# A change to a kernel

A Trainium2 kernel in raw Bass. Each change is traced through the code before it is run; then its result is given, and at the end why.

## The inputs

From the reference program:

~~~python
kernel_name = 'mk_adj_resnorm_d2_adj_r2_01cb90'
~~~

The reference program's inputs, by name, type and shape:

~~~text
x: float32 [128, 128, 128]
adj: float32 [128, 128]
L0_gnn_W1: float32 [256, 128]
L0_gnn_b1: float32 [256]
L0_gnn_g1: float32 [256]
L0_gnn_be1: float32 [256]
L0_gnn_W2: float32 [128, 256]
L0_gnn_b2: float32 [128]
L0_gnn_g2: float32 [128]
L0_gnn_be2: float32 [128]
L1_gnn_Wg0: float32 [128, 128]
L1_gnn_bg0: float32 [128]
L1_gnn_Wg1: float32 [128, 128]
L1_gnn_bg1: float32 [128]
L1_gnn_Wih: float32 [4, 512, 128]
L1_gnn_Whh: float32 [4, 512, 128]
L1_gnn_bih: float32 [4, 512]
L1_gnn_bhh: float32 [4, 512]
~~~

## The kernel

This version passes the check below. Parts that the changes do not touch are left out, as marked.

~~~python
from contextlib import ExitStack
from dataclasses import dataclass
import numpy as np
import concourse.bass as bass
from concourse import mybir
ALU = mybir.AluOpType
ACT = mybir.ActivationFunctionType
AX_X = mybir.AxisListType.X
F32 = mybir.dt.float32
F16 = mybir.dt.float16
P = 128
BANK = 512
CB = BANK // P
GB = 2 * CB
EPS = 1e-5
W_SCALE = 16.0
I, F, G, O = range(4)
T_TILE = 16
@dataclass(frozen=True)
class Unit:
    p: int
    tile: int
    s: int
    @property
    def first(self):
        return self.s == 0
    @property
    def last(self):
        return self.s == self.p - 1
    @property
    def windows(self):
        return min(CB, P // self.p - CB * self.tile)
    @property
    def cols(self):
        return BANK if self.p == 1 else self.windows * P
    @property
    def gates(self):
        return (G, I, O) if self.first else (G, I, F, O)
    def times(self):
        t0 = self.p * CB * self.tile + self.s
        return slice(t0, t0 + self.p * (self.windows - 1) + 1, self.p)
def sources(u):
    if u.p == 3:
        return [Unit(2, min(12 * u.tile + 11, 125) // 8, 1)]
    if u.p == 4:
        return [Unit(2, (16 * u.tile + 15) // 8, 1), Unit(3, min((16 * u.tile + 15) // 12, 10), 2)]
    return []
def late_units():
    at = {}
    for tile in range(16):
        for s in range(2):
            at[Unit(2, tile, s)] = 4.0 * (2 * tile + 2.5 * s)
    for tile in range(11):
        for s in range(3):
            at[Unit(3, tile, s)] = 25.0 + 6.0 * (3 * tile + s)
    for tile in range(8):
        for s in range(4):
            at[Unit(4, tile, s)] = 80.0 + 9.06 * (4 * tile + s) if tile < 4 else 1000.0 + 10 * s + tile
    waiting, order = sorted(at, key=lambda u: (at[u], u.p, u.tile)), []
    while waiting:
        done = set(order)
        for u in waiting:
            needs = sources(u) + ([] if u.first else [Unit(u.p, u.tile, u.s - 1)])
            if all(v in done for v in needs):
                break
        waiting.remove(u)
        order.append(u)
    return order
N_EARLY = 2 * 16
UNITS = [Unit(1, n, 0) for n in range(N_EARLY)] + late_units()
NUMBER = {u: n for n, u in enumerate(UNITS)}
GATE0 = [sum(len(u.gates) for u in UNITS[:n]) for n in range(len(UNITS) + 1)]
PART0 = [sum(not u.first for u in UNITS[:n]) for n in range(len(UNITS) + 1)]
EARLY_RING, LATE_RING = 3, 6
def gate_bank(q):
    return q % EARLY_RING if q < GATE0[N_EARLY] else (q - GATE0[N_EARLY]) % LATE_RING
def ln_slots():
    turns, adds, moments, scalings = {}, {}, {}, {}
    end = len(UNITS) - 1
    def put(table, n, piece):
        table.setdefault(min(n, end), []).append(piece)
    wanted = []
    for tile in range(P // T_TILE):
        ready = max(NUMBER[v] for v in sources(Unit(4, tile, 0))) + 1
        wanted.append((max(ready, NUMBER[Unit(4, tile, 0)]), tile, range(0, 3)))
        wanted.append((NUMBER[Unit(4, tile, 3)] + 1, tile, range(3, 4)))
    free = 0
    for at, tile, rows in sorted(wanted, key=lambda w: w[:2]):
        for r in rows:
            at = free = max(at, free)
            put(turns, at, (tile, r))
            put(adds, at + 1, (tile, r))
            free += 1
        put(moments, at + 1, (tile, rows.start))
        for r in rows:
            put(scalings, at + 3 + (r - rows.start), (tile, r))
    return turns, adds, moments, scalings
TURNS, ADDS, MOMENTS, SCALINGS = ln_slots()
def in_order(table):
    return [piece for n in sorted(table) for piece in table[n]]
TURN_ORDER, ADD_ORDER, MOMENT_ORDER, SCALING_ORDER = (
    in_order(t) for t in (TURNS, ADDS, MOMENTS, SCALINGS))
assert TURN_ORDER == ADD_ORDER
def moment_rows(piece):
    return range(0, 3) if piece[1] == 0 else range(3, 4)
def moment_of(tile, r):
    return MOMENT_ORDER.index((tile, 0 if r < 3 else 3))
def resnorm_gnn_kernel(nc, x, adj, W1, b1, g1, be1, W2, b2, g2, be2,
                       Wg0, bg0, Wg1, bg1, Wih, Whh, bih, bhh, out):
    B = x.shape[0]
    H1 = W1.shape[0] // P
    CHUNKS = B // CB
    GROUPS = B // GB
    GCOLS = GB * P
    PERIODS = Wih.shape[0]
    NG = 4 * PERIODS
    TILES = P // T_TILE
    assert x.shape[1:] == (P, P) and H1 == 2 and B == P and GROUPS == 16 and PERIODS == 4
    x_rows = x.rearrange("b n d -> n b d")
    x1_dram = nc.dram_tensor("x1_scratch", [B, P, P], F32, kind="Internal").ap()
    x1_rows = x1_dram.rearrange("b n d -> n b d")
    with ExitStack() as ctx:
        def sb(name, shape, dt=F32):
            return ctx.enter_context(nc.sbuf_tensor(name, shape, dt))
        def sem(name):
            return ctx.enter_context(nc.semaphore(name))
# ... lines 127 to 129 left out
        minus_half = sb("minus_half", [P, 16])
# ... lines 131 to 155 left out
        hist = store[:, 1, :].bitcast(F16).rearrange("p (s t b) -> p s t b", s=2, b=B)
        slots = store[:, 0, :].rearrange("p (k n) -> p k n", n=GCOLS)
# ... lines 158 to 161 left out
        res = [ring[:, k, :].rearrange("p (b n) -> p b n", b=GB) for k in range(4)]
# ... lines 163 to 166 left out
        def z_slot(g):
            return slots[:, g, :].rearrange("p (b n) -> p b n", b=GB)
        def gnn16(g):
            return slots[:, g, :].bitcast(F16).rearrange("p (s h n) -> p s h n", s=2, h=2)
        CELLS = {2: 3, 3: 3, 4: 4}
        cell_bufs, hid_bufs = {}, {}
        for n, (p, k) in enumerate((p, k) for p, count in CELLS.items() for k in range(count)):
            cell_bufs[p, k] = slots[:, n // 2, n % 2 * BANK:(n % 2 + 1) * BANK]
# ... lines 175 to 186 left out
        N_CONSTS = 8
        W_JOBS = (2 * NG - 4) // 4
        ln_stats = sb("ln_stats", [P, GB, 6])
        ln_mv = sb("ln_mv", [P, 2, 5, GB])
        end_stats = sb("end_stats", [P, 2, 4, CB, 6])
        end_mv = sb("end_mv", [P, 4, 5, 4 * CB])
        ps = ctx.enter_context(nc.psum_tensor("ps", [P, 8, BANK], F32))
        U0, Z, H0, U1, GNN = (3, 4), (5, 6), (7, 3), (4, 5), (6, 7)
        TURN = 6
# ... lines 196 to 209 left out
        z_ready, z_turned, y_ready, y_stats, ln_var, ln_step, ln_rstd, x1_ready = (
            sem(n) for n in ("z_ready", "z_turned", "y_ready", "y_stats", "ln_var", "ln_step", "ln_rstd",
                             "x1_ready"))
# ... lines 213 to 215 left out
        gnn_summed, gnn_hi_done, gnn_lo_done = sem("gnn_summed"), sem("gnn_hi_done"), sem("gnn_lo_done")
        gate_summed, gate_done, cell_part, cell_done, tanh_done, hid_done, hi_done, lo_done = (
            sem(n) for n in ("gate_summed", "gate_done", "cell_part", "cell_done", "tanh_done", "hid_done",
                             "hi_done", "lo_done"))
# ... lines 220 to 224 left out
        def split_weights(job):
            if job < PERIODS:
                return wih[:, :, job * BANK:(job + 1) * BANK]
            return whh[:, :, (job - PERIODS) * BANK:(job - PERIODS + 1) * BANK]
        def wait(eng, semaphore, count):
            if not isinstance(count, int) or count > 0:
                eng.wait_ge(semaphore, count)
        def chunks_by_four(eng, body):
            for c in range(4):
                body(c, c)
            with eng.Fori(1, CHUNKS // 4) as k:
                for q in range(4):
                    body(k * 4 + q, q)
        def columns(buffer, u):
            if u.p == 1:
                return buffer[:, 0:BANK].rearrange("k (t b) -> k t b", b=CB)
            return buffer[:, 0:u.cols].rearrange("k (w b) -> k w b", b=B)
        def unit_input(u, part):
            if u.p == 1:
                return gnn16(u.tile // 2)[:, part, u.tile % 2, :].rearrange("k (t b) -> k t b", b=CB)
            return hist[:, part, u.times(), :]
        def unit_output(u, part):
            if u.p == 1:
                return hist[:, part, :, u.tile * CB:(u.tile + 1) * CB]
            if u.last:
                return hist[:, part, u.times(), :]
            return columns(hid_bufs[u.p, u.tile % CELLS[u.p]][:, part, :], u)
        def unit_cell(n):
            u = UNITS[n]
            if u.p == 1:
                return acts[:, n % 2, G, :]
            return cell_bufs[u.p, u.tile % CELLS[u.p]][:, 0:u.cols]
        block = ctx.enter_context(nc.Block())
        @block.sync
        def _(sp):
            sp.dma_start(adj_n[:], adj).then_inc(ld_adj, 16)
            def load_x(c, slot):
                wait(sp, agg_summed, c - 3)
                sp.dma_start(x_in[:, slot, :].rearrange("p (b d) -> p b d", b=CB),
                             x_rows[:, bass.ds(c * CB, CB), :]).then_inc(x_loaded[slot], 16)
# ... lines 265 to 275 left out
            for k, v in enumerate((bg0, bg1)):
                sp.dma_start(bg_rows[:, k, :], v.rearrange("(a n) -> a n", a=1).broadcast_to([P, P]))\
                    .then_inc(ld_bg, 16)
            sp.dma_start(wg0_sb[:], Wg0).then_inc(ld_wg, 16)
            sp.dma_start(wg1_sb[:], Wg1).then_inc(ld_wg, 16)
            sp.dma_start(lstm_rows[:, 0:NG, :], Wih.rearrange("a (g p) d -> p (a g) d", p=P)).then_inc(ld_lstm, 16)
            sp.dma_start(lstm_rows[:, NG:2 * NG - 4, :],
                         Whh[1:PERIODS].rearrange("a (g p) d -> p (a g) d", p=P)).then_inc(ld_lstm, 16)
# ... lines 284 to 286 left out
            def load_residual(g):
                sp.dma_start(res[g % 4], x_rows[:, g * GB:(g + 1) * GB, :]).then_inc(res_loaded[g % 4], 16)
            def spill(g):
                sp.wait_ge(x1_ready, g + 1)
                sp.dma_start(x1_rows[:, g * GB:(g + 1) * GB, :], res[g % 4]).then_inc(x1_spilled[g % 4], 16)
            sp.wait_ge(chan_summed, H1 * CHUNKS)
            for g in range(4):
                load_residual(g)
            for g in range(GROUPS):
                spill(g)
                if 2 <= g < GROUPS - 2:
                    sp.wait_ge(x1_spilled[(g - 2) % 4], 16 * ((g - 2) // 4 + 1))
                    sp.wait_ge(u0_summed, 2 * (g - 1))
                    load_residual(g + 2)
            def load_x1(tile):
                sp.dma_start(x1_tile[tile % X1_RING], x1_dram[:, tile * T_TILE:(tile + 1) * T_TILE, :])\
                    .then_inc(x1_loaded[tile % X1_RING], 16)
# ... lines 304 to 325 left out
        def _(pool):
# ... lines 327 to 333 left out
            for m in (ident, ident16):
                nc.gpsimd.affine_select(out=m[:], in_=m[:], compare_op=ALU.not_equal, fill=1.0, base=0,
                                        pattern=[[-1, P]], channel_multiplier=1).then_inc(consts_done, 1)
            pool.wait_ge(prep_dve, DEG_STEP)
            nc.gpsimd.tensor_tensor(small[:, 4:5], small[:, 3:4], minus_half[:, 0:1], ALU.pow)\
                .then_inc(dinv_done, 1)
            for n, cols in enumerate((slice(0, H1), slice(H1, H1 + 1))):
                pool.wait_ge(bn_moments, H1 if n == 0 else H1 + 1)
                width = cols.stop - cols.start
                nc.gpsimd.tensor_scalar(bn_rstd[:, cols], mean_var[:, cols, 1], EPS, 1.0, ALU.add, ALU.mult)\
                    .then_inc(bn_rstd_done, 1)
                pool.wait_ge(bn_rstd_done, 2 * n + 1)
                nc.gpsimd.tensor_tensor(bn_rstd[:, cols], bn_rstd[:, cols], minus_half[:, 0:width], ALU.pow)\
                    .then_inc(bn_rstd_done, 1)
            for g in range(GROUPS):
                pool.wait_ge(ln_var, g + 1)
                nc.gpsimd.tensor_tensor(ln_mv[:, g % 2, 4, :], ln_mv[:, g % 2, 3, :], minus_half[:, 0:GB], ALU.pow)\
                    .then_inc(ln_rstd, 1)
            for n, piece in enumerate(MOMENT_ORDER):
                rows = moment_rows(piece)
                cols = slice(rows.start * CB, rows.stop * CB)
                pool.wait_ge(end_var, n + 1)
                nc.gpsimd.tensor_tensor(end_mv[:, piece[0] % 4, 4, cols], end_mv[:, piece[0] % 4, 3, cols],
                                        minus_half[:, 0:CB * len(rows)], ALU.pow).then_inc(end_rstd, 1)
        @block.tensor
        def _(pe):
# ... lines 360 to 363 left out
            for j in range(4):
                last = nc.tensor.transpose(ps[:, 3, j * P:(j + 1) * P], w12_rows[:, j, :], ident[:])
            last.then_inc(prep_pe, 1)
            pe.wait_ge(prep_dve, ADJT_STEP)
            nc.tensor.matmul(ps[:, 2, 0:P], ones[:], adjT[:], start=True, stop=True).then_inc(prep_pe, 1)
# ... lines 369 to 373 left out
            def aggregate(k, j):
                c, q = 4 * k + j, j % 4
                pe.wait_ge(x_loaded[q], 16 * (k + j // 4 + 1))
                wait(pe, agg_copied, c - 1)
                for b in range(CB):
                    last = nc.tensor.matmul(ps[:, q % 2, b * P:(b + 1) * P], x_in[:, q, b * P:(b + 1) * P],
                                            ahatT[:], start=True, stop=True)
                last.then_inc(agg_summed, 1)
            def channels(c, q):
                pe.wait_ge(agg_copied, c + 1)
                wait(pe, chan_stored, H1 * (c - 1))
                for h in range(H1):
                    nc.tensor.matmul(ps[:, 2 + 2 * (q % 2) + h, :], w1T[:, h, :], aggT[:, q % 2, :],
                                     start=True, stop=True).then_inc(chan_summed, 1)
# ... lines 388 to 400 left out
            for job in range(W_JOBS):
                wait(pe, w_lo_done, job - 1)
                for j in range(4):
                    last = nc.tensor.transpose(ps[:, 6 + job % 2, j * P:(j + 1) * P],
                                               lstm_rows[:, job * 4 + j, :], ident[:])
                last.then_inc(w_turned, 1)
            def second_layer(c, q):
                pe.wait_ge(relu_done, H1 * (c + 1))
                wait(pe, out_stored, c - 1)
                for h in range(H1):
                    last = nc.tensor.matmul(ps[:, q % 2, :], w2T[:, h, :], relu1[:, q % 2, h, :],
                                            start=(h == 0), stop=(h == H1 - 1))
                last.then_inc(out_summed, 1)
            chunks_by_four(pe, second_layer)
            def lstm_unit(n):
                u = UNITS[n]
                for v in sources(u):
                    pe.wait_ge(lo_done, NUMBER[v] + 1)
                if u.p == 1:
                    pe.wait_ge(gnn_lo_done, u.tile + 1)
                if u.p == 2 and u.first:
                    pe.wait_ge(lo_done, N_EARLY)
                late_ring = n >= N_EARLY
                for j, gate in enumerate(u.gates):
                    q = GATE0[n] + j
                    freed = q - (LATE_RING if q >= GATE0[N_EARLY] + LATE_RING else EARLY_RING) + 1
                    wait(pe, gate_done, freed)
                    acc = columns(ps[:, gate_bank(q), :], u)
                    col = (4 * (u.p - 1) + gate) * P
                    w_hi, w_lo = wih[:, 0, col:col + P], wih[:, 1, col:col + P]
                    x_hi, x_lo = unit_input(u, 0), unit_input(u, 1)
                    nc.tensor.matmul(acc, w_hi, x_hi, start=True, stop=False)
                    nc.tensor.matmul(acc, w_hi, x_lo, start=False, stop=False)
                    last = nc.tensor.matmul(acc, w_lo, x_hi, start=False, stop=u.first)
                    if not u.first:
                        before = Unit(u.p, u.tile, u.s - 1)
                        col -= 4 * P
                        w_hi, w_lo = whh[:, 0, col:col + P], whh[:, 1, col:col + P]
                        h_hi, h_lo = unit_output(before, 0), unit_output(before, 1)
                        if j == 0:
                            pe.wait_ge(hi_done, NUMBER[before] + 1)
                        nc.tensor.matmul(acc, w_hi, h_hi, start=False, stop=False)
                        nc.tensor.matmul(acc, w_lo, h_hi, start=False, stop=False)
                        if j == 0:
                            pe.wait_ge(lo_done, NUMBER[before] + 1)
                        last = nc.tensor.matmul(acc, w_hi, h_lo, start=False, stop=True)
                    last.then_inc(gate_summed, 1)
            def turn_z(g):
                pe.wait_ge(z_ready, g + 1)
                for h in range(2):
                    wait(pe, y_ready, 2 * (g - 1) + h + 1)
                    if h == 0:
                        wait(pe, u1_copied, 2 * (g - 2))
                    else:
                        wait(pe, gnn_lo_done, 2 * (g - 3) + 1)
                    for b in range(CB):
                        last = nc.tensor.transpose(ps[:, Z[h], b * P:(b + 1) * P], z_slot(g)[:, h * CB + b, :],
                                                   ident[:])
                    last.then_inc(z_turned, 1)
            def mix_u0(g):
                pe.wait_ge(x1_ready, g + 1)
                for h in range(2):
                    wait(pe, h0_copied if h == 0 else u1_copied, 2 * g if h == 0 else 2 * g - 1)
                    for b in range(CB):
                        last = nc.tensor.matmul(ps[:, U0[h], b * P:(b + 1) * P], res[g % 4][:, h * CB + b, :],
                                                adjT[:], start=True, stop=True)
                    last.then_inc(u0_summed, 1)
            def layer_h0(g):
                for h in range(2):
                    pe.wait_ge(u0_copied, 2 * g + h + 1)
                    if h == 0:
                        wait(pe, gnn_lo_done, 2 * g)
                    nc.tensor.matmul(ps[:, H0[h], :], bias_l[:, 0, :], bias_bt[:].rearrange("p b n -> p (b n)"),
                                     start=True, stop=False)
                    nc.tensor.matmul(ps[:, H0[h], :], wg0_sb[:], z_slot(g)[:, h * CB:(h + 1) * CB, :].rearrange(
                        "p b n -> p (b n)"), start=False, stop=True).then_inc(h0_summed, 1)
            def layer_u1(g):
                for h in range(2):
                    pe.wait_ge(h0_copied, 2 * g + h + 1)
                    if h == 1:
                        wait(pe, y_ready, 2 * min(g + 2, GROUPS - 1) + 1)
                    for b in range(CB):
                        last = nc.tensor.matmul(ps[:, U1[h], b * P:(b + 1) * P], h0T[:, h * CB + b, :],
                                                wg1_sb[:], start=True, stop=True)
                    last.then_inc(u1_summed, 1)
            def mix_gnn(g):
                for h in range(2):
                    pe.wait_ge(u1_copied, 2 * g + h + 1)
                    if h == 0:
                        wait(pe, y_ready, 2 * min(g + 2, GROUPS - 1) + 2)
                    nc.tensor.matmul(ps[:, GNN[h], :], bias_l[:, 1, :], bias_tb[:].rearrange("p n b -> p (n b)"),
                                     start=True, stop=False)
                    by_time = ps[:, GNN[h], :].rearrange("p (n b) -> p n b", b=CB)
                    for b in range(CB):
                        last = nc.tensor.matmul(by_time[:, :, b], u1[:, h * CB + b, :], adjT[:],
                                                start=False, stop=(b == CB - 1))
                    last.then_inc(gnn_summed, 1)
            def turn_h(tile, r):
# ... lines 499 to 501 left out
                else:
                    for v in sources(Unit(4, tile, 0)):
                        pe.wait_ge(lo_done, NUMBER[v] + 1)
                wait(pe, end_added, n - 1)
                for m in range(CB):
                    t = tile * T_TILE + 4 * m + r
                    acc = ps[:, TURN + n % 2, m * P:(m + 1) * P]
                    nc.tensor.matmul(acc, hist[:, 0, t, :], ident16[:], start=True, stop=False)
                    last = nc.tensor.matmul(acc, hist[:, 1, t, :], ident16[:], start=False, stop=True)
                last.then_inc(h_turned, 1)
            pe.wait_ge(w_lo_done, W_JOBS)
            pe.wait_ge(out_stored, CHUNKS)
            turn_z(0)
            turn_z(1)
            for g in range(GROUPS):
                if g >= 1:
                    lstm_unit(2 * g - 2)
                mix_u0(g)
                if g + 2 < GROUPS:
                    turn_z(g + 2)
                layer_h0(g)
                if g >= 1:
                    lstm_unit(2 * g - 1)
                layer_u1(g)
                mix_gnn(g)
            lstm_unit(N_EARLY - 2)
            lstm_unit(N_EARLY - 1)
            pe.wait_ge(u1_copied, 2 * GROUPS)
            pe.wait_ge(gnn_lo_done, 2 * GROUPS)
            for n in range(N_EARLY, len(UNITS)):
                lstm_unit(n)
                for tile, r in TURNS.get(n, ()):
                    turn_h(tile, r)
        @block.scalar
        def _(act):
            act.wait_ge(prep_dve, PREP_STEPS)
            def copy_agg(c, q):
                act.wait_ge(agg_summed, c + 1)
                wait(act, chan_summed, H1 * (c - 1))
                nc.scalar.activation(aggT[:, q % 2, :], ps[:, q % 2, :], ACT.Copy).then_inc(agg_copied, 1)
            def store_channels(c, q):
                for h in range(H1):
                    act.wait_ge(chan_summed, H1 * c + h + 1)
                    nc.scalar.activation(store[:, h, bass.ds(c * BANK, BANK)], ps[:, 2 + 2 * (q % 2) + h, :],
                                         ACT.Identity, bias=vec[:, VB1 + h:VB1 + h + 1])\
                        .then_inc(chan_stored, 1)
# ... lines 548 to 564 left out
            def relu_chunk(c, q):
                wait(act, out_summed, c - 1)
                for h in range(H1):
                    nc.scalar.activation(relu1[:, q % 2, h, :], store[:, h, bass.ds(c * BANK, BANK)], ACT.Relu,
                                         bias=bn_shift[:, h:h + 1], scale=bn_scale[:, h:h + 1])\
                        .then_inc(relu_done, 1)
            chunks_by_four(act, relu_chunk)
            act.wait_ge(bn_ready, 2)
            def gates(n):
                u = UNITS[n]
                for j, gate in enumerate(u.gates):
                    q = GATE0[n] + j
                    act.wait_ge(gate_summed, q + 1)
                    if j == 0:
                        wait(act, lo_done, n - 1)
                    row = 4 * (u.p - 1) + gate
                    nc.scalar.activation(acts[:, n % 2, gate, 0:u.cols], ps[:, gate_bank(q), 0:u.cols],
                                         ACT.Tanh if gate == G else ACT.Sigmoid,
                                         bias=gate_bias[:, row:row + 1], scale=1.0 / W_SCALE)\
                        .then_inc(gate_done, 1)
            def tanh_cell(n):
                act.wait_ge(cell_done, n + 1)
                nc.scalar.activation(tanh_c[:, n % 2, 0:UNITS[n].cols], unit_cell(n), ACT.Tanh)\
                    .then_inc(tanh_done, 1)
            def affine_z(g):
                z = slots[:, g, :]
                nc.scalar.activation(z, z, ACT.Identity, bias=bn_shift[:, H1:H1 + 1],
                                     scale=bn_scale[:, H1:H1 + 1]).then_inc(z_ready, 1)
            def copy_u0(g, h):
                act.wait_ge(u0_summed, 2 * g + h + 1)
                nc.scalar.activation(slots[:, g, h * BANK:(h + 1) * BANK], ps[:, U0[h], :], ACT.Copy)\
                    .then_inc(u0_copied, 1)
            def relu_h0(g, h):
                act.wait_ge(h0_summed, 2 * g + h + 1)
                nc.scalar.activation(h0T[:, h * CB:(h + 1) * CB, :].rearrange("p b n -> p (b n)"), ps[:, H0[h], :],
                                     ACT.Relu).then_inc(h0_copied, 1)
            def copy_u1(g, h):
                act.wait_ge(u1_summed, 2 * g + h + 1)
                nc.scalar.activation(u1[:, h * CB:(h + 1) * CB, :].rearrange("p b n -> p (b n)"), ps[:, U1[h], :],
                                     ACT.Copy).then_inc(u1_copied, 1)
            def gnn_hi(g, h):
                act.wait_ge(gnn_summed, 2 * g + h + 1)
                nc.scalar.activation(gnn16(g)[:, 0, h, :], ps[:, GNN[h], :], ACT.Relu).then_inc(gnn_hi_done, 1)
            for g in range(3):
                affine_z(g)
            for g in range(GROUPS):
                if g >= 1:
                    gates(2 * g - 2)
                copy_u0(g, 0)
                copy_u0(g, 1)
                if g >= 1:
                    tanh_cell(2 * g - 2)
                relu_h0(g, 0)
                relu_h0(g, 1)
                if g + 3 < GROUPS:
                    affine_z(g + 3)
                if g >= 1:
                    gates(2 * g - 1)
                copy_u1(g, 0)
                if g >= 1:
                    tanh_cell(2 * g - 1)
                copy_u1(g, 1)
                gnn_hi(g, 0)
                gnn_hi(g, 1)
            for n in range(N_EARLY - 2, len(UNITS)):
                gates(n)
                tanh_cell(n)
        @block.vector
        def _(dve):
            steps = [0]
            def link(instruction):
                instruction.then_inc(prep_dve, 1)
                steps[0] += 1
                dve.wait_ge(prep_dve, steps[0])
# ... lines 639 to 684 left out
            def channel_stats(c, q):
                for h in range(H1):
                    dve.wait_ge(chan_stored, H1 * c + h + 1)
                    nc.vector.bn_stats(st1[:, h, bass.ds(c, 1), :].rearrange("p c s -> p (c s)"),
                                       store[:, h, bass.ds(c * BANK, BANK)]).then_inc(chan_stats, 1)
            chunks_by_four(dve, channel_stats)
            def batch_norm(first, n, rstd_count, gamma, beta, step0):
                cols = slice(first, first + n)
                dve.wait_ge(bn_rstd_done, rstd_count)
                dve.wait_ge(bn_moments, first + n)
                nc.vector.tensor_tensor(bn_scale[:, cols], vec[:, gamma:gamma + n], bn_rstd[:, cols], ALU.mult)\
                    .then_inc(bn_step, 1)
                dve.wait_ge(bn_step, step0 + 1)
                nc.vector.tensor_tensor(bn_shift[:, cols], mean_var[:, cols, 0], bn_scale[:, cols], ALU.mult)\
                    .then_inc(bn_step, 1)
                dve.wait_ge(bn_step, step0 + 2)
                nc.vector.tensor_tensor(bn_shift[:, cols], vec[:, beta:beta + n], bn_shift[:, cols],
                                        ALU.subtract).then_inc(bn_ready, 1)
# ... lines 703 to 712 left out
            def store_out(c, q):
                dve.wait_ge(out_summed, c + 1)
                nc.vector.tensor_scalar(store[:, 0, bass.ds(c * BANK, BANK)], ps[:, q % 2, :],
                                        vec[:, VB2:VB2 + 1], None, ALU.add).then_inc(out_stored, 1)
                dve.wait_ge(out_stored, c + 1)
                nc.vector.bn_stats(st2[:, bass.ds(c, 1), :].rearrange("p c s -> p (c s)"),
                                   store[:, 0, bass.ds(c * BANK, BANK)]).then_inc(out_stats, 1)
# ... lines 720 to 723 left out
            def cell(n):
                u = UNITS[n]
                i, f, gg = (acts[:, n % 2, gate, 0:u.cols] for gate in (I, F, G))
                dve.wait_ge(gate_done, GATE0[n] + 2)
                if u.first:
                    nc.vector.tensor_tensor(unit_cell(n), i, gg, ALU.mult).then_inc(cell_done, 1)
                    return
                c = unit_cell(n)
                nc.vector.tensor_tensor(gg, i, gg, ALU.mult).then_inc(cell_part, 1)
                dve.wait_ge(gate_done, GATE0[n] + 3)
                nc.vector.tensor_tensor(c, f, c, ALU.mult).then_inc(cell_part, 1)
                dve.wait_ge(cell_part, 2 * PART0[n] + 2)
                nc.vector.tensor_tensor(c, gg, c, ALU.add).then_inc(cell_done, 1)
            def hidden(n):
                u = UNITS[n]
                hid = acts[:, n % 2, O, 0:u.cols]
                hi, lo = unit_output(u, 0), unit_output(u, 1)
                dve.wait_ge(gate_done, GATE0[n + 1])
                dve.wait_ge(tanh_done, n + 1)
                nc.vector.tensor_tensor(hid, hid, tanh_c[:, n % 2, 0:u.cols], ALU.mult).then_inc(hid_done, 1)
                dve.wait_ge(hid_done, n + 1)
                nc.vector.tensor_copy(hi, columns(hid, u)).then_inc(hi_done, 1)
                dve.wait_ge(hi_done, n + 1)
                nc.vector.tensor_tensor(lo, columns(hid, u), hi, ALU.subtract).then_inc(lo_done, 1)
            def residual(g):
                dve.wait_ge(res_loaded[g % 4], 16 * (g // 4 + 1))
                for h in range(2):
                    dve.wait_ge(z_turned, 2 * g + h + 1)
                    y = res[g % 4][:, h * CB:(h + 1) * CB, :].rearrange("p b n -> p (b n)")
                    nc.vector.tensor_tensor(y, ps[:, Z[h], :], y, ALU.add).then_inc(y_ready, 1)
            def moments(stats, mv, steps, steps_before, var_done):
                (even, even_m2), (odd, odd_m2) = ((stats[:, :, k], stats[:, :, k + 1]) for k in (1, 4))
                diff, mean, m2, var = (mv[:, k, :] for k in range(4))
                nc.vector.tensor_tensor(diff, even, odd, ALU.subtract).then_inc(steps, 1)
                nc.vector.scalar_tensor_tensor(m2, even_m2, P * EPS, odd_m2, ALU.add, ALU.add).then_inc(steps, 1)
                dve.wait_ge(steps, steps_before + 1)
                nc.vector.scalar_tensor_tensor(mean, diff, -0.5, even, ALU.mult, ALU.add).then_inc(steps, 1)
                nc.vector.scalar_tensor_tensor(var, diff, 0.25, diff, ALU.mult, ALU.mult).then_inc(steps, 1)
                dve.wait_ge(steps, steps_before + 4)
                nc.vector.scalar_tensor_tensor(var, m2, 1.0 / P, var, ALU.mult, ALU.add).then_inc(var_done, 1)
            def x1_moments(g):
                dve.wait_ge(y_ready, 2 * g + 2)
                for b in range(GB):
                    nc.vector.bn_stats(ln_stats[:, b, :], res[g % 4][:, b, :]).then_inc(y_stats, 1)
                dve.wait_ge(y_stats, GB * (g + 1))
                moments(ln_stats[:, :, :], ln_mv[:, g % 2, :, :], ln_step, 4 * g, ln_var)
            def x1_scale(g):
                dve.wait_ge(ln_step, 4 * (g + 1))
                dve.wait_ge(ln_rstd, g + 1)
                for b in range(GB):
                    row = res[g % 4][:, b, :]
                    last = nc.vector.tensor_scalar(row, row, ln_mv[:, g % 2, 1, b:b + 1], ln_mv[:, g % 2, 4, b:b + 1],
                                                   ALU.subtract, ALU.mult)
                last.then_inc(x1_ready, 1)
            def gnn_lo(g):
                for h in range(2):
                    dve.wait_ge(gnn_hi_done, 2 * g + h + 1)
                    nc.vector.scalar_tensor_tensor(gnn16(g)[:, 1, h, :], ps[:, GNN[h], :], 0.0,
                                                   gnn16(g)[:, 0, h, :], ALU.max, ALU.subtract)\
                        .then_inc(gnn_lo_done, 1)
            def end_add(tile, r):
                n = ADD_ORDER.index((tile, r))
                rows = x1_tile[tile % X1_RING].rearrange("p (m r) d -> p r m d", r=4)[:, r, :, :]
                dve.wait_ge(h_turned, n + 1)
                dve.wait_ge(x1_loaded[tile % X1_RING], 16 * (tile // X1_RING + 1))
                nc.vector.tensor_tensor(rows, ps[:, TURN + n % 2, :].rearrange("p (m d) -> p m d", m=CB), rows,
                                        ALU.add).then_inc(end_added, 1)
                dve.wait_ge(end_added, n + 1)
                for m in range(CB):
                    nc.vector.bn_stats(end_stats[:, tile % 2, r, m, :], rows[:, m, :]).then_inc(end_stats_done, 1)
            def end_moments(piece):
                n = MOMENT_ORDER.index(piece)
                tile, rows = piece[0], moment_rows(piece)
                dve.wait_ge(end_stats_done, CB * (ADD_ORDER.index((tile, rows.stop - 1)) + 1))
                cols = slice(rows.start * CB, rows.stop * CB)
                moments(end_stats[:, tile % 2, :, :, :].rearrange("p r m s -> p (r m) s")[:, cols, :],
                        end_mv[:, tile % 4, :, cols], end_step, 4 * n, end_var)
            def end_scale(tile, r):
                n = moment_of(tile, r)
                dve.wait_ge(end_step, 4 * (n + 1))
                dve.wait_ge(end_rstd, n + 1)
                mean, rstd = end_mv[:, tile % 4, 1, :], end_mv[:, tile % 4, 4, :]
                for m in range(CB):
                    row = x1_tile[tile % X1_RING][:, 4 * m + r, :]
                    k = r * CB + m
                    last = nc.vector.tensor_scalar(row, row, mean[:, k:k + 1], rstd[:, k:k + 1],
                                                   ALU.subtract, ALU.mult)
                last.then_inc(end_scaled, 1)
            for g in range(2):
                residual(g)
                x1_moments(g)
            for g in range(2):
                x1_scale(g)
            for g in range(GROUPS):
                if g >= 1:
                    cell(2 * g - 2)
                if g + 2 < GROUPS:
                    residual(g + 2)
                if g >= 1:
                    hidden(2 * g - 2)
                if g + 2 < GROUPS:
                    x1_moments(g + 2)
                if g >= 1:
                    cell(2 * g - 1)
                if g + 2 < GROUPS:
                    x1_scale(g + 2)
                if g >= 1:
                    hidden(2 * g - 1)
                gnn_lo(g)
            for n in range(N_EARLY - 2, len(UNITS)):
                cell(n)
                if n < len(UNITS) - 1:
                    for tile, r in ADDS.get(n, ()):
# ... lines 837 to 849 left out
ADJT_STEP = 1
DEG_STEP = 9
SCALED_STEP = 10
PREP_STEPS = 38
_INS = ['x', 'adj', 'L0_gnn_W1', 'L0_gnn_b1', 'L0_gnn_g1', 'L0_gnn_be1', 'L0_gnn_W2', 'L0_gnn_b2',
        'L0_gnn_g2', 'L0_gnn_be2', 'L1_gnn_Wg0', 'L1_gnn_bg0', 'L1_gnn_Wg1', 'L1_gnn_bg1',
        'L1_gnn_Wih', 'L1_gnn_Whh', 'L1_gnn_bih', 'L1_gnn_bhh']
_OUTS = [((128, 128, 128), 'float32')]
def kernel(**inputs):
# ... lines 859 to 864 left out
    for name in _INS:
        a = _np.ascontiguousarray(inputs[name])
        arrays[f"in_{name}_dram"] = a
        args.append(nc.dram_tensor(f"in_{name}_dram", a.shape, _mybir.dt.from_np(a.dtype), kind="ExternalInput").ap())
    for i, (shape, dtype) in enumerate(_OUTS):
        dt = _mybir.dt.from_np(_np.dtype(dtype))
        args.append(nc.dram_tensor(f"out_{i}_dram", shape, dt, kind="ExternalOutput").ap())
# ... lines 872 to 876 left out
~~~

## The check

Each version is built for the chip and then run in the instruction-level simulator with its race detector on. The run must end, and the outputs must be finite and agree with the reference within bounds. A version can fail by a data race, a semaphore race, a deadlock, NaN or inf, wrong values, a read of memory that it has not written, or a refusal by the build. The simulator fills memory that was never written with NaN and refuses most reads of bytes that still belong to an earlier tile. The race detector takes semaphore waits and drains, with what follows from them, as order. Queue order serves between TensorE's matmuls and transposes, except in the row-tile case below; on another engine it does not order a compute instruction's write after an earlier compute instruction's read, whatever the distance. It also counts as data races, when nothing orders them, two engines on one PSUM bank and 32-partition quadrant, reads included; two matmuls from different row tiles of one tiling mode into one bank and quadrant; and two Pool instructions in which different Q7 cores both read or both write the same 16 partitions, the cores being counted from each operand's start partition. A wait on an engine's compute instruction covers its earlier compute instructions. Most reads of SBUF or PSUM bytes last written under another tensor's name are refused, padding included.

## Change 1, to the kernel above

~~~diff
--- before.py
+++ after.py
@@ -36,15 +36,21 @@
     @property
     def gates(self):
         return (G, I, O) if self.first else (G, I, F, O)
+    @property
+    def blocked(self):
+        return self.p == 1 and self.tile >= N_GROUPED
     def times(self):
         t0 = self.p * CB * self.tile + self.s
         return slice(t0, t0 + self.p * (self.windows - 1) + 1, self.p)
 def sources(u):
+    if u.p == 2:
+        return [Unit(1, N_GROUPED + (8 * u.tile + 7) // 32, 0)]
     if u.p == 3:
         return [Unit(2, min(12 * u.tile + 11, 125) // 8, 1)]
     if u.p == 4:
         return [Unit(2, (16 * u.tile + 15) // 8, 1), Unit(3, min((16 * u.tile + 15) // 12, 10), 2)]
     return []
+N_EARLY, N_GROUPED = 2 * 16, 28
 def late_units():
     at = {}
     for tile in range(16):
@@ -66,14 +72,22 @@
         waiting.remove(u)
         order.append(u)
     return order
-N_EARLY = 2 * 16
+FILLS = [()] + [(2 * g, 2 * g + 1) for g in range(13)] + [(26,), (27,)]
 UNITS = [Unit(1, n, 0) for n in range(N_EARLY)] + late_units()
 NUMBER = {u: n for n, u in enumerate(UNITS)}
 GATE0 = [sum(len(u.gates) for u in UNITS[:n]) for n in range(len(UNITS) + 1)]
 PART0 = [sum(not u.first for u in UNITS[:n]) for n in range(len(UNITS) + 1)]
 EARLY_RING, LATE_RING = 3, 6
 def gate_bank(q):
-    return q % EARLY_RING if q < GATE0[N_EARLY] else (q - GATE0[N_EARLY]) % LATE_RING
+    return q % EARLY_RING if q < GATE0[N_GROUPED] else (q - GATE0[N_GROUPED]) % LATE_RING
+def gate_before(q):
+    first = GATE0[N_GROUPED]
+    if q < first + EARLY_RING:
+        return q - EARLY_RING
+    return q - LATE_RING if q >= first + LATE_RING else -1
+LN_PIECES = [(0, 0, 4), (0, 4, 8)] + [(g, 0, 8) for g in range(1, 16)]
+def pieces_through(g):
+    return g + 2
 def ln_slots():
     turns, adds, moments, scalings = {}, {}, {}, {}
     end = len(UNITS) - 1
@@ -168,6 +182,7 @@
             return slots[:, g, :].rearrange("p (b n) -> p b n", b=GB)
         def gnn16(g):
             return slots[:, g, :].bitcast(F16).rearrange("p (s h n) -> p s h n", s=2, h=2)
+        last_gnn16 = slots[:, GROUPS - 2:GROUPS, :].bitcast(F16).rearrange("p g (s h n) -> p g s h n", s=2, h=2)
         CELLS = {2: 3, 3: 3, 4: 4}
         cell_bufs, hid_bufs = {}, {}
         for n, (p, k) in enumerate((p, k) for p, count in CELLS.items() for k in range(count)):
@@ -236,14 +251,26 @@
                 for q in range(4):
                     body(k * 4 + q, q)
         def columns(buffer, u):
+            if u.blocked:
+                return buffer[:, 0:BANK].rearrange("k (q t b) -> k t q b", q=4, b=CB)
             if u.p == 1:
                 return buffer[:, 0:BANK].rearrange("k (t b) -> k t b", b=CB)
             return buffer[:, 0:u.cols].rearrange("k (w b) -> k w b", b=B)
+        def gate_columns(buffer, u):
+            if u.blocked:
+                return buffer[:, 0:BANK].rearrange("k (g h n) -> k g h n", g=2, h=2)
+            return columns(buffer, u)
         def unit_input(u, part):
+            if u.blocked:
+                n0 = (u.tile - N_GROUPED) * P
+                return last_gnn16[:, :, part, :, n0:n0 + P]
             if u.p == 1:
                 return gnn16(u.tile // 2)[:, part, u.tile % 2, :].rearrange("k (t b) -> k t b", b=CB)
             return hist[:, part, u.times(), :]
         def unit_output(u, part):
+            if u.blocked:
+                t0 = 32 * (u.tile - N_GROUPED)
+                return hist[:, part, t0:t0 + 32, B - 4 * CB:B].rearrange("k t (q b) -> k t q b", b=CB)
             if u.p == 1:
                 return hist[:, part, :, u.tile * CB:(u.tile + 1) * CB]
             if u.last:
@@ -287,7 +314,7 @@
             def load_residual(g):
                 sp.dma_start(res[g % 4], x_rows[:, g * GB:(g + 1) * GB, :]).then_inc(res_loaded[g % 4], 16)
             def spill(g):
-                sp.wait_ge(x1_ready, g + 1)
+                sp.wait_ge(x1_ready, pieces_through(g))
                 sp.dma_start(x1_rows[:, g * GB:(g + 1) * GB, :], res[g % 4]).then_inc(x1_spilled[g % 4], 16)
             sp.wait_ge(chan_summed, H1 * CHUNKS)
             for g in range(4):
@@ -345,10 +372,22 @@
                 pool.wait_ge(bn_rstd_done, 2 * n + 1)
                 nc.gpsimd.tensor_tensor(bn_rstd[:, cols], bn_rstd[:, cols], minus_half[:, 0:width], ALU.pow)\
                     .then_inc(bn_rstd_done, 1)
-            for g in range(GROUPS):
-                pool.wait_ge(ln_var, g + 1)
-                nc.gpsimd.tensor_tensor(ln_mv[:, g % 2, 4, :], ln_mv[:, g % 2, 3, :], minus_half[:, 0:GB], ALU.pow)\
+            for n, (g, b0, b1) in enumerate(LN_PIECES):
+                mv = ln_mv[:, g % 2, :, :]
+                pool.wait_ge(ln_var, n + 1)
+                nc.gpsimd.tensor_tensor(mv[:, 4, b0:b1], mv[:, 3, b0:b1], minus_half[:, 0:b1 - b0], ALU.pow)\
                     .then_inc(ln_rstd, 1)
+                if g == 0:
+                    continue
+                pool.wait_ge(ln_step, 4 * (n + 1))
+                pool.wait_ge(ln_rstd, n + 1)
+                if g == 1:
+                    pool.wait_ge(x1_ready, n)
+                for b in range(GB):
+                    row = res[g % 4][:, b, :]
+                    last = nc.gpsimd.tensor_scalar(row, row, mv[:, 1, b:b + 1], mv[:, 4, b:b + 1],
+                                                   ALU.subtract, ALU.mult)
+                last.then_inc(x1_ready, 1)
             for n, piece in enumerate(MOMENT_ORDER):
                 rows = moment_rows(piece)
                 cols = slice(rows.start * CB, rows.stop * CB)
@@ -417,15 +456,11 @@
                 for v in sources(u):
                     pe.wait_ge(lo_done, NUMBER[v] + 1)
                 if u.p == 1:
-                    pe.wait_ge(gnn_lo_done, u.tile + 1)
-                if u.p == 2 and u.first:
-                    pe.wait_ge(lo_done, N_EARLY)
-                late_ring = n >= N_EARLY
+                    pe.wait_ge(gnn_lo_done, 2 * GROUPS if u.blocked else u.tile + 1)
                 for j, gate in enumerate(u.gates):
                     q = GATE0[n] + j
-                    freed = q - (LATE_RING if q >= GATE0[N_EARLY] + LATE_RING else EARLY_RING) + 1
-                    wait(pe, gate_done, freed)
-                    acc = columns(ps[:, gate_bank(q), :], u)
+                    wait(pe, gate_done, gate_before(q) + 1)
+                    acc = gate_columns(ps[:, gate_bank(q), :], u)
                     col = (4 * (u.p - 1) + gate) * P
                     w_hi, w_lo = wih[:, 0, col:col + P], wih[:, 1, col:col + P]
                     x_hi, x_lo = unit_input(u, 0), unit_input(u, 1)
@@ -446,8 +481,8 @@
                         last = nc.tensor.matmul(acc, w_hi, h_lo, start=False, stop=True)
                     last.then_inc(gate_summed, 1)
             def turn_z(g):
-                pe.wait_ge(z_ready, g + 1)
                 for h in range(2):
+                    pe.wait_ge(z_ready, 1 + h if g == 0 else g + 2)
                     wait(pe, y_ready, 2 * (g - 1) + h + 1)
                     if h == 0:
                         wait(pe, u1_copied, 2 * (g - 2))
@@ -458,8 +493,8 @@
                                                    ident[:])
                     last.then_inc(z_turned, 1)
             def mix_u0(g):
-                pe.wait_ge(x1_ready, g + 1)
                 for h in range(2):
+                    pe.wait_ge(x1_ready, 1 + h if g == 0 else pieces_through(g))
                     wait(pe, h0_copied if h == 0 else u1_copied, 2 * g if h == 0 else 2 * g - 1)
                     for b in range(CB):
                         last = nc.tensor.matmul(ps[:, U0[h], b * P:(b + 1) * P], res[g % 4][:, h * CB + b, :],
@@ -514,20 +549,19 @@
             turn_z(0)
             turn_z(1)
             for g in range(GROUPS):
-                if g >= 1:
-                    lstm_unit(2 * g - 2)
                 mix_u0(g)
                 if g + 2 < GROUPS:
                     turn_z(g + 2)
                 layer_h0(g)
-                if g >= 1:
-                    lstm_unit(2 * g - 1)
+                for n in FILLS[g][:1]:
+                    lstm_unit(n)
                 layer_u1(g)
+                for n in FILLS[g][1:]:
+                    lstm_unit(n)
                 mix_gnn(g)
-            lstm_unit(N_EARLY - 2)
-            lstm_unit(N_EARLY - 1)
             pe.wait_ge(u1_copied, 2 * GROUPS)
-            pe.wait_ge(gnn_lo_done, 2 * GROUPS)
+            for n in range(N_GROUPED, N_EARLY):
+                lstm_unit(n)
             for n in range(N_EARLY, len(UNITS)):
                 lstm_unit(n)
                 for tile, r in TURNS.get(n, ()):
@@ -586,8 +620,8 @@
                 act.wait_ge(cell_done, n + 1)
                 nc.scalar.activation(tanh_c[:, n % 2, 0:UNITS[n].cols], unit_cell(n), ACT.Tanh)\
                     .then_inc(tanh_done, 1)
-            def affine_z(g):
-                z = slots[:, g, :]
+            def affine_z(g, cols=slice(0, GCOLS)):
+                z = slots[:, g, cols]
                 nc.scalar.activation(z, z, ACT.Identity, bias=bn_shift[:, H1:H1 + 1],
                                      scale=bn_scale[:, H1:H1 + 1]).then_inc(z_ready, 1)
             def copy_u0(g, h):
@@ -605,28 +639,29 @@
             def gnn_hi(g, h):
                 act.wait_ge(gnn_summed, 2 * g + h + 1)
                 nc.scalar.activation(gnn16(g)[:, 0, h, :], ps[:, GNN[h], :], ACT.Relu).then_inc(gnn_hi_done, 1)
-            for g in range(3):
-                affine_z(g)
+            affine_z(0, slice(0, BANK))
+            affine_z(0, slice(BANK, GCOLS))
+            affine_z(1)
+            affine_z(2)
             for g in range(GROUPS):
-                if g >= 1:
-                    gates(2 * g - 2)
                 copy_u0(g, 0)
                 copy_u0(g, 1)
-                if g >= 1:
-                    tanh_cell(2 * g - 2)
+                if g + 3 < GROUPS:
+                    affine_z(g + 3)
                 relu_h0(g, 0)
                 relu_h0(g, 1)
-                if g + 3 < GROUPS:
-                    affine_z(g + 3)
-                if g >= 1:
-                    gates(2 * g - 1)
+                for n in FILLS[g][:1]:
+                    gates(n)
                 copy_u1(g, 0)
-                if g >= 1:
-                    tanh_cell(2 * g - 1)
+                for n in FILLS[g][:1]:
+                    tanh_cell(n)
                 copy_u1(g, 1)
+                for n in FILLS[g][1:]:
+                    gates(n)
+                    tanh_cell(n)
                 gnn_hi(g, 0)
                 gnn_hi(g, 1)
-            for n in range(N_EARLY - 2, len(UNITS)):
+            for n in range(N_GROUPED, len(UNITS)):
                 gates(n)
                 tanh_cell(n)
         @block.vector
@@ -745,12 +780,11 @@
                 nc.vector.tensor_copy(hi, columns(hid, u)).then_inc(hi_done, 1)
                 dve.wait_ge(hi_done, n + 1)
                 nc.vector.tensor_tensor(lo, columns(hid, u), hi, ALU.subtract).then_inc(lo_done, 1)
-            def residual(g):
+            def residual(g, h):
                 dve.wait_ge(res_loaded[g % 4], 16 * (g // 4 + 1))
-                for h in range(2):
-                    dve.wait_ge(z_turned, 2 * g + h + 1)
-                    y = res[g % 4][:, h * CB:(h + 1) * CB, :].rearrange("p b n -> p (b n)")
-                    nc.vector.tensor_tensor(y, ps[:, Z[h], :], y, ALU.add).then_inc(y_ready, 1)
+                dve.wait_ge(z_turned, 2 * g + h + 1)
+                y = res[g % 4][:, h * CB:(h + 1) * CB, :].rearrange("p b n -> p (b n)")
+                nc.vector.tensor_tensor(y, ps[:, Z[h], :], y, ALU.add).then_inc(y_ready, 1)
             def moments(stats, mv, steps, steps_before, var_done):
                 (even, even_m2), (odd, odd_m2) = ((stats[:, :, k], stats[:, :, k + 1]) for k in (1, 4))
                 diff, mean, m2, var = (mv[:, k, :] for k in range(4))
@@ -761,16 +795,20 @@
                 nc.vector.scalar_tensor_tensor(var, diff, 0.25, diff, ALU.mult, ALU.mult).then_inc(steps, 1)
                 dve.wait_ge(steps, steps_before + 4)
                 nc.vector.scalar_tensor_tensor(var, m2, 1.0 / P, var, ALU.mult, ALU.add).then_inc(var_done, 1)
-            def x1_moments(g):
-                dve.wait_ge(y_ready, 2 * g + 2)
-                for b in range(GB):
+            def x1_moments(n):
+                g, b0, b1 = LN_PIECES[n]
+                dve.wait_ge(y_ready, 2 * g + b1 // CB)
+                for b in range(b0, b1):
                     nc.vector.bn_stats(ln_stats[:, b, :], res[g % 4][:, b, :]).then_inc(y_stats, 1)
-                dve.wait_ge(y_stats, GB * (g + 1))
-                moments(ln_stats[:, :, :], ln_mv[:, g % 2, :, :], ln_step, 4 * g, ln_var)
-            def x1_scale(g):
-                dve.wait_ge(ln_step, 4 * (g + 1))
-                dve.wait_ge(ln_rstd, g + 1)
-                for b in range(GB):
+                if g >= 2:
+                    dve.wait_ge(x1_ready, pieces_through(g - 2))
+                dve.wait_ge(y_stats, GB * g + b1)
+                moments(ln_stats[:, b0:b1, :], ln_mv[:, g % 2, :, b0:b1], ln_step, 4 * n, ln_var)
+            def x1_scale(n):
+                g, b0, b1 = LN_PIECES[n]
+                dve.wait_ge(ln_step, 4 * (n + 1))
+                dve.wait_ge(ln_rstd, n + 1)
+                for b in range(b0, b1):
                     row = res[g % 4][:, b, :]
                     last = nc.vector.tensor_scalar(row, row, ln_mv[:, g % 2, 1, b:b + 1], ln_mv[:, g % 2, 4, b:b + 1],
                                                    ALU.subtract, ALU.mult)
@@ -809,28 +847,25 @@
                     last = nc.vector.tensor_scalar(row, row, mean[:, k:k + 1], rstd[:, k:k + 1],
                                                    ALU.subtract, ALU.mult)
                 last.then_inc(end_scaled, 1)
-            for g in range(2):
-                residual(g)
-                x1_moments(g)
-            for g in range(2):
-                x1_scale(g)
+            residual(0, 0)
+            x1_moments(0)
+            residual(0, 1)
+            x1_moments(1)
+            x1_scale(0)
+            residual(1, 0)
+            residual(1, 1)
+            x1_scale(1)
+            x1_moments(2)
             for g in range(GROUPS):
-                if g >= 1:
-                    cell(2 * g - 2)
                 if g + 2 < GROUPS:
-                    residual(g + 2)
-                if g >= 1:
-                    hidden(2 * g - 2)
-                if g + 2 < GROUPS:
-                    x1_moments(g + 2)
-                if g >= 1:
-                    cell(2 * g - 1)
-                if g + 2 < GROUPS:
-                    x1_scale(g + 2)
-                if g >= 1:
-                    hidden(2 * g - 1)
+                    residual(g + 2, 0)
+                    residual(g + 2, 1)
+                    x1_moments(g + 3)
+                for n in FILLS[g]:
+                    cell(n)
+                    hidden(n)
                 gnn_lo(g)
-            for n in range(N_EARLY - 2, len(UNITS)):
+            for n in range(N_GROUPED, len(UNITS)):
                 cell(n)
                 if n < len(UNITS) - 1:
                     for tile, r in ADDS.get(n, ()):
~~~

### Trace

1. The diff, in order.
 - `Unit.blocked`; `sources` gains a `u.p == 2` branch returning `Unit(1, N_GROUPED + ...)`; `N_EARLY, N_GROUPED` move above `late_units`.
 - `FILLS`, `gate_bank` split at `GATE0[N_GROUPED]`, `gate_before`, `LN_PIECES`, `pieces_through`.
 - `last_gnn16`, `columns`, `gate_columns`, `unit_input`, `unit_output` for blocked units: slots 14 and 15, `hist`.
 - sync: `spill` waits on `pieces_through(g)`.
 - Pool: loop over `LN_PIECES`; it now scales `res` for g >= 1 and increments `x1_ready`.
 - PE: the `lstm_unit` waits, the `turn_z` and `mix_u0` waits, the main order and the tail.
 - ACT: `affine_z` in halves for g = 0, fills in a new order.
 - DVE: `residual(g, h)`, `x1_moments(n)`, `x1_scale(n)`, a new order.

2. Names at import. `sources` now reads `N_GROUPED`, which is assigned before `late_units()` is called. For p = 2 the index is `28 + (8 * tile + 7) // 32`: tile 0 gives 28, tile 3 gives 28, tile 4 gives 29, tile 15 gives 31. `NUMBER` has all four units. `FILLS` has 1 + 13 + 2 = 16 entries and covers units 0 to 27 once each.

3. One user of `sources` is the scheduler in `late_units`, whose loop the diff leaves alone: `done = set(order)`, then `for u in waiting:` with `needs = sources(u) + ...` and `if all(v in done for v in needs): break`. Does `done` ever hold a `Unit(1, ...)`? `order` starts as `[]` and receives only keys of `at`, which are p = 2, 3 and 4. The early units are put in front only afterwards, by `UNITS = [Unit(1, n, 0) ...] + late_units()`. So no p = 2 unit can ever satisfy the test.

4. First trip of `while waiting`, with `done` empty. Every p = 2 unit needs a `Unit(1, 28..31, 0)`, which is absent. Every p = 3 unit needs some `Unit(2, ., 1)`, also absent. Every p = 4 unit needs a p = 2 and a p = 3 unit, also absent. The `for` ends without a `break`, and Python leaves `u` at the last element. The largest `at` is `1000.0 + 10 * 3 + 7` = 1037, for `Unit(4, 7, 3)`. `waiting.remove(u); order.append(u)` therefore puts `Unit(4, 7, 3)` first.

5. Second trip: `done` = {Unit(4, 7, 3)}, nobody's need, so the fall-through takes `Unit(4, 6, 3)` (1036). The reverse order goes on. The loop still terminates, because each trip removes one unit, so nothing is raised here. `UNITS` has 32 + 32 + 33 + 32 = 129 entries, with `UNITS[32] = Unit(4, 7, 3)`. Its source `Unit(2, 15, 1)` has `at` = 4 * 32.5 = 130 and comes later, after the sixteen p = 4 units at 1000 and above and others above 130. Its predecessor `Unit(4, 7, 2)` (1027) also comes later.

6. Does an import assertion stop this? `assert TURN_ORDER == ADD_ORDER`: `at` never decreases as pieces are put, both tables append in that same order, and clamping to `end` keeps it, so the lists match. `MOMENT_ORDER.index` finds every piece. The visible shape assertions are untouched. Lines 304 to 325 and 499 to 501 are left out and are not relied on.

7. Early phase, LayerNorm. `LN_PIECES` is (0,0,4), (0,4,8), (1,0,8), and so on, so piece n = g + 1 for g >= 1 and `pieces_through(g)` = g + 2 counts its increment. Can DVE and Pool increments of `x1_ready` be confused? DVE gives increments 1 and 2 by `x1_scale(0)` and `x1_scale(1)`. Pool waits `pool.wait_ge(x1_ready, n)` with n = 2 at g = 1 before its own, so value 3 always means group 1 is scaled. This closes.

8. `ln_mv[:, g % 2]` reuse: `x1_moments` for group 2 waits `x1_ready` 2, for group 3 waits 3, for group 15 waits 15, before `moments` overwrites the slot. `ln_stats` reuse: the previous `moments` waits `steps_before + 4`, which covers all four readers of the stats, before the next `bn_stats`. On Pool, the `pow` result is awaited by `ln_rstd, n + 1` before `tensor_scalar` reads it. The operands are all SBUF, as the Trainium skill requires for GpSimd.

9. Early waits around the loop. At g = 0, PE `mix_u0(0)` needs `x1_ready` 1 and 2, made by DVE ahead of its loop. `turn_z(2)` needs `z_ready` 4: the affine calls give 1, 2 (g = 0), 3 (g = 1), 4 (g = 2). `mix_u0(7)` needs 9, from Pool piece 8, whose `ln_var` comes from `x1_moments(8)` in DVE trip 5. `mix_u0(15)` needs 17, from piece 16, issued in DVE trip 13. Fills: at g = 1, `lstm_unit(0)` and `lstm_unit(1)` need `gnn_lo_done` 1 and 2, from `gnn_lo(0)`. At g = 15, unit 27 needs 28, and `gnn_lo(13)` supplies it. PE, ACT and DVE list each fill before `mix_gnn`, `gnn_hi` and `gnn_lo` respectively, so no cycle forms.

10. Banks at the change of ring. `GATE0[28]` = 84. Gates 84 to 86 use banks 0 to 2 and wait for gates 81 to 83. Gates 87 to 89 use banks 3 to 5 with count 0. Their last other readers are the copies of U0, H0[1], U1 and Z, covered by `pe.wait_ge(u1_copied, 2 * GROUPS)` and the `gnn_lo_done` 32 wait of unit 28. Gate 90 returns to bank 0 and waits for gate 84.

11. Blocked layout. `last_gnn16[:, :, part, :, n0:n0 + P]` is [128, 2, 2, 128], the shape of `gate_columns`. Its 128 inner columns are 32 times by 4 batches. `columns` reads (q t b) as t, q, b, matching `hist[..., t0:t0 + 32, 112:128]`. There are three free dims on each side. Units 28 to 31 can complete, which brings `lo_done` to 32.

12. Now PE reaches n = 32, `lstm_unit(32)`, `u = Unit(4, 7, 3)`. Its first lines are `for v in sources(u): pe.wait_ge(lo_done, NUMBER[v] + 1)`, with v = `Unit(2, 15, 1)` and `Unit(3, 10, 2)`. `Unit(3, 10, 2)` has `at` = 25 + 6 * 32 = 217, the next highest after the 1000s, since `Unit(4, 3, 3)` is at about 215.9. Sixteen late units stand at 1000 and above, so its number is 32 + 16 = 48, and the wait is for at least 49. `Unit(2, 15, 1)` has a still higher number.

13. Who can raise `lo_done` past 32? Only `hidden(n)` increments it, once per n in order. `hidden(32)` waits `gate_done >= GATE0[33]`. ACT's `gates(32)` waits `gate_summed, q + 1` for q = `GATE0[32]`. That increment comes from PE matmuls behind the blocked wait. PE waits on DVE, DVE on ACT, and ACT on PE.

14. Weighing. The early pipeline, where Pool's new in-place scaling of `res` is the riskiest access, closes through `ln_var`, `ln_rstd` and `x1_ready`. The late order is certain to be wrong on every schedule, because `done` never contains a p = 1 unit and the fall-through picks the last unit. The first thing met should be a hang at the first late unit, before any wrong value could be stored from it. The forecast is a deadlock.

Verdict before the run: it deadlocks (chance of passing: 2 in 100).

### Result

The version deadlocked.

~~~text
DeadlockException: Deadlock detected!
simulate(): machine quiescent with 20 timeline(s) still parked — deadlock:
  core 0 I-2071: parked on SemWait { wait: SyncWait { sync_type: semaphore, id: 162, ant_name: Some("lo_done"), wait_mode: sem_ge_imm, wait_value: Some(74), wait_reg: None }, receive_overhead_ns: 12 }
  core 0 I-213: parked on SemWait { wait: SyncWait { sync_type: semaphore, id: 175, ant_name: Some("end_scaled"), wait_mode: sem_ge_imm, wait_value: Some(1), wait_reg: None }, receive_overhead_ns: 0 }
  core 0 I-465: parked on SemWait { wait: SyncWait { sync_type: semaphore, id: 173, ant_name: Some("end_var"), wait_mode: sem_ge_imm, wait_value: Some(1), wait_reg: None }, receive_overhead_ns: 35 }
[cut]
~~~

## Trying a fix

Step 3 found it: `done` lacks the `Unit(1, ...)` sources. Step 12's source `Unit(2, 15, 1)` has 16 + 10 + 15 units ahead of it in the late order, so its number is 73 and the wait is `lo_done` 74. The printed message is cut.

~~~diff
--- before.py
+++ after.py
@@ -65,5 +65,5 @@
     waiting, order = sorted(at, key=lambda u: (at[u], u.p, u.tile)), []
     while waiting:
-        done = set(order)
+        done = set(order) | {Unit(1, n, 0) for n in range(N_EARLY)}
         for u in waiting:
             needs = sources(u) + ([] if u.first else [Unit(u.p, u.tile, u.s - 1)])
~~~

All four `Unit(1, 28..31, 0)` sources now count as done, so every trip finds an eligible unit and the late order returns to that of the passing kernel. PE's new wait of 29 to 32 on `lo_done` is met by earlier units. The early waits and PSUM banks close on recount. The remaining risk is a left-out wait before x1 tiles are loaded, should those tiles likely share slots 14 or 15, which units 28 to 31 now read. Chance of passing: 84 in 100.

The patched version passed the check.

The run confirms the cause and the forecast of a pass. The patched version was not run on a chip. The patch cures the fault: the scheduler again finds an eligible unit on every trip. It gives up nothing of the change and adds no wait to any engine. That x1 tiles share slots 14 or 15 was a guess at left-out lines, marked as likely; the run met no fault there.

## Why change 1 failed

The rule comes from the code: a list scheduler's done set must be able to come to hold every prerequisite that its candidates can name, and a search that ends without a `break` leaves `u` at the last element. Before the change, p = 2 units had `[]` as sources, so the search always found a unit. A chip would likely hang as well: the Trainium skill (Debugging Trainium Hangs) lists unsatisfiable semaphore waits as a cause of hangs.

The trace in hindsight. The forecast of a deadlock was right, and by the real cause. Steps 3 and 4 decided it, and steps 12 and 13 follow it to PE's wait. The wait that PE meets first there is the one for `Unit(2, 15, 1)`: its number is 73, so it waits for `lo_done` 74, as the message shows.

Step 8 is false in "covers all four readers of the stats". Three of the four instructions read them: those writing `diff`, `m2` and `mean`. The first `var` instruction reads only `diff`. The awaited count still covers them.

The patched version keeps the early pipeline, ring change and blocked layout, which supports the conclusions of steps 7 to 11 in the simulator.

To carry over. When a change adds a dependency to a function that a build-time list scheduler also calls, check that the scheduler's done set can contain the new prerequisite, and what its loop picks when no candidate qualifies.
